# A change to a kernel

A Trainium2 kernel in raw Bass. Each change is traced through the code before it is run; then its result is given, and at the end why.

## The inputs

From the reference program:

~~~python
kernel_name = 'mk_flamingo_gated_d2_seqx_r2_9564f7'
~~~

The reference program's inputs, by name, type and shape:

~~~text
x: float32 [2, 1024, 512]
ctx_512: float32 [2, 2048, 256]
g_xattn: float32 [2]
g_ffn: float32 [2]
L0_xattn_Wk: float32 [512, 512]
L0_xattn_bk: float32 [512]
L0_xattn_Wq: float32 [512, 512]
L0_xattn_bq: float32 [512]
L0_xattn_Wv: float32 [512, 512]
L0_xattn_bv: float32 [512]
L0_xattn_Wck: float32 [256, 512]
L0_xattn_bck: float32 [512]
L0_xattn_Wcq: float32 [512, 512]
L0_xattn_bcq: float32 [512]
L0_xattn_Wcv: float32 [256, 512]
L0_xattn_bcv: float32 [512]
L0_xattn_Wp: float32 [512, 512]
L0_xattn_bp: float32 [512]
L0_ffn_Ws: float32 [512, 8]
L0_ffn_bs: float32 [8]
L0_ffn_W1: float32 [8, 512, 2048]
L0_ffn_b1: float32 [8, 2048]
L0_ffn_W2: float32 [8, 2048, 512]
L0_ffn_b2: float32 [8, 512]
L1_xattn_Wq: float32 [512, 512]
L1_xattn_bq: float32 [512]
L1_xattn_Wk: float32 [256, 512]
L1_xattn_bk: float32 [512]
L1_xattn_Wv: float32 [256, 512]
L1_xattn_bv: float32 [512]
L1_xattn_Wo: float32 [512, 512]
L1_xattn_bo: float32 [512]
L1_ffn_Wr: float32 [512, 8]
L1_ffn_W1: float32 [8, 512, 2048]
L1_ffn_b1: float32 [8, 2048]
L1_ffn_W2: float32 [8, 2048, 512]
L1_ffn_b2: float32 [8, 512]
~~~

## The kernel

This version passes the check below. Parts that the changes do not touch are left out, as marked.

~~~python
from contextlib import ExitStack
import concourse.bass as bass
import numpy as np
from concourse import mybir
F32 = mybir.dt.float32
F32R = mybir.dt.float32r
BF16 = mybir.dt.bfloat16
FP16 = mybir.dt.float16
I32 = mybir.dt.int32
ALU = mybir.AluOpType
ACT = mybir.ActivationFunctionType
AX = mybir.AxisListType
P = 128
B, T, D = 2, 1024, 512
TC, CC = 2048, 256
HEADS, HD = 16, 32
GH = P // HD
NG = HEADS // GH
UNITS = B * NG
BLK = 512
# ... lines 21 to 24 left out
SCALE = float(np.float32(1.0 / np.sqrt(HD)))
# ... lines 26 to 28 left out
class Phase:
# ... lines 30 to 34 left out
    def __exit__(self, *what):
        if self.sems and what[0] is None and self.name != "keep":
# ... lines 37 to 42 left out
    def sb(self, name, shape, dtype=F32):
        return self.stack.enter_context(self.nc.sbuf_tensor(f"{self.name}_{name}", shape, dtype))
    def ps(self, name, shape=(P, BLK), dtype=F32):
        return self.stack.enter_context(self.nc.psum_tensor(f"{self.name}_{name}", list(shape), dtype))
    def sem(self, name):
        self.sems.append(self.stack.enter_context(self.nc.semaphore(f"{self.name}_{name}")))
        return self.sems[-1]
def constants(nc, keep, g_xattn, g_ffn):
    c = {"keep": keep}
    for name, shape, dtype in (("ident", [P, P], F32), ("identr", [P, P], F32R), ("onesf", [P, P], F32),
                               ("onesb", [P, P], BF16), ("lowerb", [P, P], BF16), ("maskq", [P, P], F32R),
                               ("maskk", [P, P], F32R), ("gates", [P, 4], F32), ("tanhg", [P, 4], F32),
                               ("slot", [P, BLK], FP16), ("eps", [P, 1], F32)):
        c[name] = keep.sb(name, shape, dtype)
    with Phase(nc, "const") as ph:
# ... lines 58 to 60 left out
        filled, made, loaded, done, ends = (ph.sem(x) for x in ("filled", "made", "loaded", "done", "ends"))
        with nc.Block() as block:
            @block.sync
            def _(sp):
# ... lines 65 to 67 left out
            def _(pool):
# ... lines 69 to 73 left out
                pool.affine_select(out=c["ident"][:, :], in_=zero[:, :], compare_op=ALU.not_equal, fill=1.0,
# ... lines 75 to 82 left out
            def _(dve):
                dve.wait_ge(made, 1)
                dve.tensor_copy(c["identr"][:, :], c["ident"][:, :])
                dve.tensor_copy(c["maskq"][:, :], tri[:, 0, :])
                dve.tensor_copy(c["maskk"][:, :], tri[:, 1, :])
                dve.tensor_copy(c["lowerb"][:, :], tri[:, 2, :])
                dve.tensor_copy(c["onesb"][:, :], c["onesf"][:, :])
                dve.tensor_copy(c["slot"][:, :], sloti[:, :]).then_inc(done, 1)
                dve.wait_ge(done, 1)
            @block.scalar
            def _(act):
# ... lines 94 to 97 left out
def project(nc, name, c, src, tokens, width, norm, rows_out, cols_out):
    C, NT, J = width // P, BLK // P, tokens // BLK
    units = 4 * (len(rows_out) + len(cols_out))
    n_rows = 4 * len(rows_out)
    RING = 4
# ... lines 103 to 105 left out
    with Phase(nc, name) as ph:
# ... lines 107 to 110 left out
        xin = ph.sb("xin", [P, NT, width])
        xn = ph.sb("xn", [P, NT, width]) if norm else xin
# ... lines 113 to 120 left out
        bank = [ph.ps(f"bank{n}") for n in range(RING)]
        turn = [ph.ps(f"turn{n}") for n in range(2)]
# ... lines 123 to 131 left out
        before = [sum(stores[q] for q in range(k % RING, k, RING)) for k in range(units)]
# ... lines 133 to 139 left out
        with nc.Block() as block:
            @block.sync
            def _(sp):
                for s in range(RING):
                    sp.sem_inc(stored[s], 1)
                for n, (w, bias, _) in enumerate(rows_out + cols_out):
# ... lines 146 to 175 left out
            def _(pool):
                pool.dma_start(xin[:, :, :], src[0:BLK, :].rearrange("(t p) d -> p t d", p=P)).then_inc(x_in, DMA)
                with pool.Fori(1, B * J) as i:
                    pool.wait_ge(x_used, i)
                    pool.sem_inc(x_asked, 1)
# ... lines 181 to 183 left out
            def _(pe):
                def turn_tokens(i):
                    pe.wait_ge(normed, i + 1)
                    for ch in range(C):
                        pe.wait_ge(xT_ready, i * C + (ch + 1))
                        for t in range(NT):
                            mm = pe.transpose(turn[ch % 2][:, t * P:(t + 1) * P], xn[:, t, ch * P:(ch + 1) * P],
                                              c["ident"][:, :])
                        mm.then_inc(turned, 1)
                def body(i, par, last):
                    pe.wait_ge(xT_ready, i * C + (C + 2))
                    for k in range(units):
                        if k == TURN_AT and not last:
# ... lines 197 to 203 left out
                        for ch in range(C):
                            for w, x in ((wH, xH), (wH, xL), (wL, xH)):
                                w, x = w[k // 4][:, ch, :], x[par][:, ch, :]
                                if k < n_rows:
                                    w = w[:, part]
                                    mm = pe.matmul(bank[k % RING][:, :], w, x, start=n == 0, stop=n == 3 * C - 1)
                                else:
                                    x = x[:, part]
                                    mm = pe.matmul(bank[k % RING][:, :], x, w, start=n == 0, stop=n == 3 * C - 1)
                                n += 1
                        mm.then_inc(product, 1)
                pe.sem_inc(product, 1)
# ... lines 216 to 218 left out
            def _(act):
# ... lines 220 to 229 left out
                def body(i, par, last):
                    for k in range(units):
                        if k == NORM_AT and not last:
                            deviation(i + 1)
                        if k == TURN_AT and not last:
# ... lines 235 to 250 left out
            def _(dve):
                dve.sem_inc(evacuated, RING)
                dve.sem_inc(xT_ready, 2)
                links = 2 if norm else 0
                def prepare(i, first=False):
                    dve.wait_ge(x_in, i * DMA + DMA)
                    if norm:
# ... lines 258 to 261 left out
                        dve.sem_inc(stats_ready, 1)
# ... lines 263 to 270 left out
                        for t in range(NT):
                            op = dve.tensor_scalar(xn[:, t, :], xin[:, t, :], mv[:, t, 0:1], rstd[:, t:t + 1],
                                                   ALU.subtract, ALU.mult)
                        op.then_inc(normed, 1)
                        dve.wait_ge(normed, i + 1)
                        dve.sem_inc(x_used, 1)
                    else:
                        dve.sem_inc(normed, 1)
                def turned_low(i, par):
# ... lines 280 to 283 left out
                    if not norm:
                        dve.sem_inc(x_used, 1)
                def body(i, par, last):
                    rows = 0
                    for k in range(units):
                        if k == NORM_AT and not last:
                            prepare(i + 1)
                        if k == TURN_AT and not last:
# ... lines 292 to 314 left out
class Job:
    def __init__(self, kind, buf, keys, causal):
        self.kind, self.buf, self.keys, self.causal = kind, buf, keys, causal
        self.kb = keys // P
        self.steps = []
        for qb in range(T // BLK):
            n = min(self.kb, (qb + 1) * BLK // P) if causal else self.kb
            whole = qb * BLK // P + 1 if causal else n
            self.steps += [(qb, kb, max(0, kb * P - qb * BLK) if causal else 0, kb == n - 1,
                            n > 4 and (kb == 0 or kb % 2 == 1) and kb < min(n - 2, whole)) for kb in range(n)]
        self.maxima = []
        for qt in range(T // P):
            n = (qt + 1) * P if causal else keys
            self.maxima += [(qt, h, part, min(BLK, n - part * BLK)) for h in range(GH)
                            for part in range((n + BLK - 1) // BLK)]
    def groups(self):
        out = []
        for m, (qt, h, part, _) in enumerate(self.maxima):
            if part % 2:
                out[-1].append(m)
            else:
                out.append([m])
        return out
    def adds(self, n):
        return sum(x[4] and x[1] > 0 for x in self.steps[:n])
    def gathers(self, n):
        return sum(x[4] and x[1] == 0 for x in self.steps[:n])
    def pooled_block(self, s):
        return any(x[4] for x in self.steps if x[0] == self.steps[s][0])
    def first_sum(self, s):
        return all(x[4] for x in self.steps[:s] if x[0] == self.steps[s][0])
def timetable(b_job, a_job, late):
    if b_job is None:
        return [("group", n) for n in range(len(a_job.groups()))] + [("top",), ("rows",)]
    SCORE, FOUR, REDUCE, FIXED, DIVISION, SIGNAL = 0.43, 1.83, 1.04, 60, 4500, 200
# ... lines 350 to 379 stand in the diff
                    events.append(("top",))
                    rows_at = k + 6
            if k == rows_at:
                events.append(("rows",))
        if not todo or rows_at and rows_at <= end + 6:
            return events
    raise AssertionError("the maxima find no place")
def attention(nc, name, c, jobs, body, repeats, sources, yT, ring=2):
    bufs = sorted({j.buf for j in jobs})
    size = {b: next(j for j in jobs if j.buf == b).keys for b in bufs}
    LOADS = 8
    with Phase(nc, name) as ph:
        KS = {b: ph.sb(f"keys{b}", [P, GH, size[b]], F32R) for b in bufs}
        QS = {b: ph.sb(f"queries{b}", [P, GH, T], F32R) for b in bufs}
        VS = {b: ph.sb(f"values{b}", [P, size[b] // P, P]) for b in bufs}
        RING = ring
        probs = ph.sb("probs", [P, RING, GH, BLK])
        psums = ph.sb("psums", [P, GH, BLK])
        pooled_sum, gathered = ph.sem("pooled_sum"), ph.sem("gathered")
        y = ph.sb("y", [P, T])
        numer = ph.sb("numer", [P, BLK])
        denom = ph.sb("denom", [P, BLK])
        parts = {k: ph.sb(f"parts{k}", [P, GH * T // P, size[b] // BLK])
# ... lines 403 to 410 stand in the diff
        (scored, exped, valued, max_ready, max_read, top_ready, row_ready, row_set, normed, y_stored, inverted,
         ones_set, cleared) = (
            ph.sem(x) for x in ("scored", "exped", "valued", "max_ready", "max_read", "top_ready", "row_ready",
                                "row_set", "normed", "y_stored", "inverted", "ones_set", "cleared"))
# ... lines 415 to 421 stand in the diff
            a = jobs[w + 1] if w + 1 < len(jobs) else None
            b = jobs[w] if w >= 0 else None
            late = 0
            if b is not None and a is not None:
                late = 9 if (w >= 1 and jobs[w - 1].buf == a.buf) else 1
            windows.append((w, b, a, timetable(b, a, late)))
        def counts(w_list):
# ... lines 429 to 435 stand in the diff
                n["qblocks"] += T // BLK if b else 0
                n["stores"] += 1 if b else 0
# ... lines 438 to 444 stand in the diff
        def run(eng, emit):
            emit(windows[0], 0, counts([]))
            with eng.Fori(0, repeats) as i:
                for k in range(body):
                    emit(windows[1 + k], i, counts(windows[:1 + k]))
            for k in range(1 + repeats * body, len(windows)):
                before = counts(windows[:k])
                emit(windows[k], repeats, {x: before[x] - repeats * per[x] for x in before})
        def uses(w):
            job = jobs[w]
            k = sum(1 for q in jobs[:w] if q.buf == job.buf)
            r = sum(1 for q in jobs[:body] if q.buf == job.buf)
            return (k, r) if w < repeats * body else (k - repeats * r, r)
        def unit(w):
            r = sum(1 for q in jobs[:body] if q.kind == jobs[w].kind)
            k = sum(1 for q in jobs[:w] if q.kind == jobs[w].kind)
            return (k, r) if w < repeats * body else (k - repeats * r, r)
        with nc.Block() as block:
            @block.sync
            def _(sp):
                def load(w, i, ahead, top_unit=None):
                    job = jobs[w]
                    queries, keys, values = sources[job.kind]
                    k, r = unit(w)
                    u = i * r + (k + ahead)
                    if top_unit is not None:
                        u = nc.s_assert_within(u, 0, top_unit)
                    done = loaded[job.buf]
                    for row, half in ((0, 0), (1, 1), (2, 0)):
                        sp.dma_start(KS[job.buf][row * HD:(row + 1) * HD, :, :].bitcast(F32),
                                     keys[bass.ds(u, 1), :, half, :].rearrange("u (h d) n -> (u d) h n", d=HD)
                                     ).then_inc(done, DMA)
                    for row, half in ((0, 0), (1, 0), (2, 1)):
                        sp.dma_start(QS[job.buf][row * HD:(row + 1) * HD, :, :].bitcast(F32),
                                     queries[bass.ds(u, 1), :, half, :].rearrange("u (h d) n -> (u d) h n", d=HD)
                                     ).then_inc(done, DMA)
                    for half in range(2):
                        t = job.kb // 2
                        sp.dma_start(VS[job.buf][:, half * t:(half + 1) * t, :],
                                     values[bass.ds(u, 1), half * t * P:(half + 1) * t * P, :]
                                     .rearrange("u (t p) f -> p (u t) f", p=P)).then_inc(done, DMA)
                sp.sem_inc(row_set, 1)
                sp.sem_inc(y_stored, 1)
                for b in bufs:
                    load(next(w for w, j in enumerate(jobs) if j.buf == b), 0, 0)
                def emit(window, i, n):
                    w, b, a, _ = window
                    if a is not None:
                        sp.wait_ge(row_ready, i * per["rows"] + (n["rows"] + 1))
                        for h in range(GH):
                            sp.dma_start(QS[a.buf][3 * HD:3 * HD + 1, h, :].bitcast(F32)
                                         .rearrange("o (t q) -> o t q", q=P),
                                         topT[h * (T // P):(h + 1) * (T // P), :].bitcast(F32)
                                         ).then_inc(row_set, DMA)
                    if b is not None:
                        sp.wait_ge(normed, i * per["qblocks"] + (n["qblocks"] + T // BLK + 1))
                        k, r = unit(w)
                        sp.dma_start(yT[bass.ds(i * r + k, 1), :, :].rearrange("u p n -> (u p) n"), y[:, :]
                                     ).then_inc(y_stored, DMA)
                    later = [q for q in range(w + 1, len(jobs)) if b is not None and jobs[q].buf == b.buf]
                    if later:
                        sp.wait_ge(valued, i * per["steps"] + (n["steps"] + RING + len(b.steps)))
                        ahead = sum(1 for z in jobs[w:later[0]] if z.kind == b.kind)
                        if w < body and (repeats - 1) * body + later[0] >= len(jobs):
                            sp.sem_inc(buffer_free, 1)
                            with sp.If(i < repeats - 1):
                                load(w, i, ahead, len([q for q in jobs if q.kind == b.kind]) - 1)
                        else:
                            load(w, i, ahead)
                run(sp, emit)
                sp.wait_ge(y_stored, 1 + DMA * len(jobs))
            @block.gpsimd
            def _(pool):
                for b in bufs:
                    op = pool.memset(KS[b][3 * HD:3 * HD + 1, :, :].bitcast(F32), 1.0)
                    op.then_inc(ones_set, 1)
                pool.sem_inc(pooled_sum, 1)
                def emit(window, i, n):
                    _, b, _, _ = window
                    for s, (qb, kb, n0, last, pooled) in enumerate(b.steps if b else []):
                        if not pooled or kb == 0:
                            continue
                        k = n["adds"] + b.adds(s)
                        if kb == 1:
# ... lines 529 to 535 stand in the diff
                                               probs[:, (n["steps"] + s) % RING, heads, :], ALU.add
                                               ).then_inc(pooled_sum, 1)
                run(pool, emit)
            @block.tensor
            def _(pe):
                pe.sem_inc(valued, RING)
                def emit(window, i, n):
                    w, b, a, events = window
                    if b is not None:
                        pe.wait_ge(row_set, i * (GH * DMA * per["rows"]) + (GH * DMA * n["rows"] + 1))
                    steps, maxima, qblocks = n["steps"], n["maxima"], n["qblocks"]
                    a_waited = False
                    def row_scores(out, m):
                        qt, h, part, cols = a.maxima[m]
                        mm = pe.matmul(out[:, 0:cols], QS[a.buf][0:3 * HD, h, qt * P:(qt + 1) * P],
                                       KS[a.buf][0:3 * HD, h, part * BLK:part * BLK + cols],
                                       start=True, stop=True)
                        if a.causal and part * BLK + cols == (qt + 1) * P:
                            mm = pe.matmul(out[:, cols - P:cols], c["identr"][:, :], c["maskq"][:, :],
                                           start=False, stop=True, skip_group_check=True)
                        return mm
                    for event in events:
# ... lines 558 to 575 stand in the diff
                                pe.wait_ge(loaded[a.buf], i * (LOADS * DMA * r) + LOADS * DMA * (k + 1))
                                a_waited = True
# ... lines 578 to 584 stand in the diff
                                pe.wait_ge(loaded[a.buf], LOADS * DMA)
# ... lines 586 to 605 stand in the diff
                                right = psums if pooled and kb == 0 else probs[:, (steps + s) % RING]
                            elif event[0] == "sums":
                                acc, first, right = den, b.first_sum(s), probs[:, (steps + s) % RING]
                            else:
                                k = n["adds"] + b.adds(s)
                                pe.wait_ge(pooled_sum, i * (2 * per["adds"]) + (2 * k + 1))
                                acc, first, right = den, False, psums
                            for h in range(GH):
                                left = VS[b.buf][:, kb, h * HD:(h + 1) * HD] if event[0] == "values" else ones
                                start = 0 if event[0] == "gathered sums" else n0
                                mm = pe.matmul(acc[h * HD:(h + 1) * HD, start:], left, right[:, h, start:],
                                               start=first, stop=last and event[0] != "gathered sums",
                                               skip_group_check=True)
                            if event[0] == "gathered sums":
                                mm.then_inc(gathered, 1)
                            elif event[0] == "sums" or pooled:
                                mm.then_inc(valued, 1)
                    if b is None:
                        pe.wait_ge(ones_set, len(bufs))
# ... lines 625 to 631 stand in the diff
                    steps = n["steps"]
                    for event in events:
                        if event[0] == "sums" and b.steps[event[1]][3]:
                            s = event[1]
                            q = n["qblocks"] + b.steps[s][0]
# ... lines 637 to 645 stand in the diff
                            out = psums
                        else:
# ... lines 648 to 662 stand in the diff
                    if any(j.causal for j in jobs if j.kind == kind):
                        dve.memset(tile[:, :, :], -3e38).then_inc(cleared, 1)
                        dve.wait_ge(cleared, 1)
                def emit(window, i, n):
                    w, b, a, events = window
                    maxima = n["maxima"]
                    for event in events:
                        if event[0] == "max":
                            qt, h, part, cols = a.maxima[event[1]]
# ... lines 672 to 678 stand in the diff
                            ms = a.groups()[g]
                            if all(a.maxima[m][3] == BLK for m in ms):
                                ms = [ms]
                            for k, m in enumerate(ms):
# ... lines 683 to 706 stand in the diff
                            out = y[:, qb * BLK:(qb + 1) * BLK]
                            q = n["qblocks"] + qb
                            dve.wait_ge(valued, i * per["steps"] + (n["steps"] + s + 1 + RING))
                            dve.tensor_copy(numer[:, :], pv[:, :]).then_inc(drained, 1)
                            dve.wait_ge(drained, i * (2 * per["qblocks"]) + (2 * q + 3))
                            dve.reciprocal(denom[:, :], denom[:, :]).then_inc(inverted, 1)
                            dve.wait_ge(inverted, i * per["qblocks"] + (q + 1))
                            dve.wait_ge(y_stored, i * (DMA * per["stores"]) + (DMA * n["stores"] + 1))
                            dve.tensor_tensor(out, numer[:, :], denom[:, :], ALU.mult).then_inc(normed, 1)
                            dve.wait_ge(normed, i * per["qblocks"] + (q + 2))
                run(dve, emit)
def out_stage(nc, name, c, yT, w_out, b_out, gate, res, dst, xn_dst, w_router, b_router, logits):
    C, NT, J = D // P, BLK // P, T // BLK
    with Phase(nc, name) as ph:
        wo = ph.sb("wo", [P, C, D])
        bo = ph.sb("bo", [P, D])
        wr = ph.sb("wr", [P, C, E])
        br = ph.sb("br", [P, E])
        yin = [ph.sb(f"yin{n}", [P, C, BLK]) for n in range(len(yT))]
        yt = ph.sb("yt", [P, C, BLK]) if len(yT) > 1 else yin[0]
        y_ready = ph.sem("y_ready")
        xres = ph.sb("xres", [P, NT, D])
        xnew = ph.sb("xnew", [P, NT, D])
        tmp = ph.sb("tmp", [P, NT, D])
        xn = ph.sb("xn", [P, NT, D])
        xT = ph.sb("xT", [P, C, BLK])
# ... lines 733 to 736 left out
        bank = [ph.ps(f"bank{n}") for n in range(4)]
        turn = [ph.ps(f"turn{n}") for n in range(2)]
        lg = ph.ps("lg", (P, NT, E))
# ... lines 740 to 745 left out
        n_weights = 4 if b_router is not None else 3
        BLOCKS = B * J
        with nc.Block() as block:
            @block.sync
            def _(sp):
# ... lines 751 to 753 left out
                if b_router is not None:
# ... lines 755 to 779 left out
            def _(pe):
                pe.wait_ge(weights, DMA * n_weights)
                def products(i, first=False):
# ... lines 783 to 788 left out
                    for t in range(NT):
                        for ch in range(C):
                            mm = pe.matmul(bank[t][:, :], yt[:, ch, t * P:(t + 1) * P], wo[:, ch, :],
                                           start=ch == 0, stop=ch == C - 1)
                        mm.then_inc(product, 1)
                def scores(i):
                    pe.wait_ge(xn_ready, i)
                    for ch in range(C):
                        pe.wait_ge(xT_ready, i * C - C + ch + 1)
                        for t in range(NT):
                            mm = pe.transpose(turn[ch % 2][:, t * P:(t + 1) * P], xn[:, t, ch * P:(ch + 1) * P],
                                              c["ident"][:, :])
                        mm.then_inc(turned, 1)
                    pe.wait_ge(xT_ready, i * C + 2)
                    pe.wait_ge(copied, i)
                    for t in range(NT):
                        for ch in range(C):
                            mm = pe.matmul(lg[:, t, :], xT[:, ch, t * P:(t + 1) * P], wr[:, ch, :],
                                           start=ch == 0, stop=ch == C - 1)
                    mm.then_inc(routed, 1)
                products(0, True)
                with pe.Fori(1, BLOCKS) as i:
                    products(i)
                    scores(i)
                scores(BLOCKS)
            @block.scalar
            def _(act):
# ... lines 816 to 819 left out
            def _(dve):
                dve.sem_inc(xT_ready, 2)
                dve.sem_inc(copied, 1)
                if b_router is None:
# ... lines 824 to 838 left out
                def residual_and_norm(i, first=False):
# ... lines 840 to 843 left out
                    dve.scalar_tensor_tensor(out=xnew[:, :, :], in0=tmp[:, :, :], scalar=gate, in1=xres[:, :, :],
                                             op0=ALU.mult, op1=ALU.add).then_inc(sum_ready, 1)
# ... lines 846 to 850 left out
                    dve.sem_inc(cleared, 1)
# ... lines 852 to 859 left out
                    for t in range(NT):
                        op = dve.tensor_scalar(xn[:, t, :], xnew[:, t, :], mv[:, t, 0:1], rstd[:, t:t + 1],
                                               ALU.subtract, ALU.mult)
# ... lines 863 to 884 left out
def route(nc, name, c, logits, k, gate, index, weight):
# ... lines 886 to 888 left out
    with Phase(nc, name) as ph:
# ... lines 890 to 909 left out
        tot = ph.ps("tot", (P, 4, E))
        pre = ph.ps("pre", (P, NTILE, E))
        col = ph.ps("col", (P, NTILE, E))
        lists = ph.ps("lists", (P, E, ST, NV))
# ... lines 914 to 919 left out
        with nc.Block() as block:
            @block.gpsimd
            def _(pool):
# ... lines 923 to 926 left out
            def _(act):
# ... lines 928 to 930 left out
            def _(pe):
# ... lines 932 to 941 left out
                for e in range(E):
                    pe.wait_ge(hot_ready, e + 1)
                    for st in range(ST):
                        for t in range(NTILE):
                            mm = pe.matmul(lists[:, e, st, :], hot[:, e % 2, t, st * P:(st + 1) * P],
                                           rec[:, t, e, :], start=t == 0, stop=t == NTILE - 1)
                    mm.then_inc(hot_used, 1)
            @block.vector
            def _(dve):
# ... lines 951 to 955 left out
                link(dve.tensor_reduce(red[:, :], logits[:, :, :], AX.X, ALU.max))
# ... lines 957 to 959 left out
                link(dve.tensor_reduce(red[:, :], prob[:, :, :], AX.X, ALU.add))
                link(dve.reciprocal(inv[:, :], red[:, :]))
                link(dve.tensor_tensor(prob[:, :, :], prob[:, :, :], over_experts(inv[:, :]), ALU.mult))
                dve.wait_ge(numbered, 1)
                for n in range(ROUNDS):
                    dve.tensor_scalar(digits[:, n, :, :], digit[:, :, :], float(4 ** (ROUNDS - 1 - n)), None,
                                      ALU.mult)
                link(dve.memset(kth[:, :], 0))
                for n in range(ROUNDS):
# ... lines 969 to 974 left out
                    with nc.allow_low_precision("small whole numbers"):
                        dve.tensor_reduce(count[:, :, :], above[:, :, :, :].rearrange("p j t e -> p j e t"),
                                          AX.X, ALU.add).then_inc(counted, 1)
                    dve.wait_ge(summed, n + 1)
                    link(dve.scalar_tensor_tensor(out=passed[:, :, :], in0=tot[:, :, :], scalar=float(k),
                                                  in1=cand[:, :, :].bitcast(F32), op0=ALU.is_ge, op1=ALU.mult))
                    link(dve.tensor_reduce(kth[:, :].bitcast(F32), passed[:, :, :].rearrange("p j e -> p e j"),
                                           AX.X, ALU.max))
# ... lines 983 to 985 left out
                with nc.allow_low_precision("small whole numbers"):
                    dve.tensor_reduce(count[:, 0, :], ge[:, :, :].rearrange("p t e -> p e t"),
                                      AX.X, ALU.add).then_inc(counted, 1)
                dve.wait_ge(summed, ROUNDS + 1)
                link(dve.tensor_scalar(need[:, :], tot[:, 0, :], -1.0, float(k), ALU.mult, ALU.add))
                def ranks(mask, n):
# ... lines 992 to 995 left out
                    while by < NTILE:
# ... lines 997 to 1004 left out
                link(dve.tensor_tensor(sel[:, :, :], sel[:, :, :], eq[:, :, :], ALU.mult))
# ... lines 1006 to 1008 left out
                link(dve.tensor_tensor(pos[:, :, :], pos[:, :, :], sel[:, :, :], ALU.mult))
# ... lines 1010 to 1026 left out
                link(dve.tensor_scalar(tokf[:, :, :], got[:, :, :, 1], float(P), None, ALU.mult))
# ... lines 1028 to 1030 left out
                link(dve.tensor_scalar(weight[:, :, :], wf[:, :, :], gate, None, ALU.mult))
def experts(nc, name, c, xn, acc, index, weight, k, w1, b1, w2, b2, gelu):
    ST, C = k // P, D // P
    UP = 2 if ST > 2 else 4
# ... lines 1035 to 1037 left out
    RING, GF = 4, 2 * BLK // k
    AHEAD = RING - 1
    TURNS = {HALF + 1: range(0, C // 2), HALF + 2: range(C // 2, C)}
    with Phase(nc, name) as ph:
# ... lines 1042 to 1058 left out
        up = [ph.ps(f"up{n}") for n in range(UP)]
        down = [ph.ps(f"down{n}") for n in range(ST)]
        turn = [ph.ps(f"turn{n}") for n in range(2)]
# ... lines 1062 to 1067 left out
        gathered, scattered = (c["keep"].sem(f"{name}_{x}") for x in ("gathered", "scattered"))
# ... lines 1069 to 1072 left out
        def ahead(e, m, last):
            if m + AHEAD < CHUNKS:
                return e, m + AHEAD
            return (None, None) if last else (e + 1, m + AHEAD - CHUNKS)
        with nc.Block() as block:
            @block.sync
            def _(sp):
# ... lines 1080 to 1096 left out
            def _(pool):
                pool.sem_inc(added, 1)
                def gather(e, first=False):
# ... lines 1100 to 1102 left out
                    pool.sem_inc(asked, 1)
                    for st in range(ST):
                        pool.indirect_dma_start(xg[:, st, :], None, xn,
                                                bass.IndirectOffsetOnAxis(ap=idx[:, st:st + 1], axis=0),
                                                compute_op=ALU.bypass).then_inc(gathered, DMA)
                def body(e, last):
                    if not last:
                        gather(e + 1)
                    for st in range(ST):
                        pool.wait_ge(y_ready, e * ST + (st + 1))
                        pool.sem_inc(asked, 1)
# ... lines 1114 to 1116 left out
                        pool.sem_inc(added, 1)
# ... lines 1118 to 1120 left out
            def _(pe):
                def turn_tokens(e, chs=range(C)):
                    pe.wait_ge(gathered, e * (ST * DMA) + ST * DMA)
                    for ch in chs:
                        pe.wait_ge(xT_ready, e * C + (ch + 1))
                        for st in range(ST):
                            mm = pe.transpose(turn[ch % 2][:, st * P:(st + 1) * P], xg[:, st, ch * P:(ch + 1) * P],
                                              c["ident"][:, :])
                        mm.then_inc(turned, 1)
                def body(e, last):
                    pe.wait_ge(xT_ready, e * C + (C + 2))
                    for m in range(CHUNKS):
                        pe.wait_ge(low_made, e * CHUNKS + (m + 1 + RING))
                        high, low = wH[:, m % RING, :], wL[:, m % RING, :]
                        if m < HALF:
                            for f in range(PART):
# ... lines 1137 to 1139 left out
                                for ch in range(C):
                                    cols = slice(ch * BLK + f * P, ch * BLK + (f + 1) * P)
                                    for w, x in ((high, xH), (high, xL), (low, xH)):
                                        mm = pe.matmul(up[ft % UP][:, 0:k], w[:, cols], x[:, ch, :],
                                                       start=n == 0, stop=n == 3 * C - 1)
                                        n += 1
                                mm.then_inc(raised, 1)
                            continue
                        if m in TURNS and not last:
                            turn_tokens(e + 1, TURNS[m])
                        pe.wait_ge(h_ready, e * FT + ((m - HALF + 1) * PART + GF))
                        for st in range(ST):
                            if m == HALF:
                                pe.wait_ge(down_read, e * ST + (st + 1))
                            for f in range(PART):
                                ft = (m - HALF) * PART + f
                                cols = slice(f * BLK, (f + 1) * BLK)
                                for n, (h, w) in enumerate(((hH, high), (hH, low), (hL, high))):
                                    mm = pe.matmul(down[st][:, :], h[:, ft, st * P:(st + 1) * P], w[:, cols],
                                                   start=ft == 0 and n == 0, stop=ft == FT - 1 and n == 2)
                            if m == CHUNKS - 1:
                                mm.then_inc(summed, 1)
                        if m < CHUNKS - 1:
                            mm.then_inc(lowered, 1)
                pe.wait_ge(b1_in, DMA)
                pe.transpose(up[0][:, 0:P], b1n, c["ident"][:, :]).then_inc(b1_turned, 1)
# ... lines 1166 to 1169 left out
            def _(act):
                act.sem_inc(gelued, UP)
                act.sem_inc(lowered, HALF - 1)
                act.sem_inc(summed, 1)
# ... lines 1174 to 1188 left out
                def body(e, last):
                    for m in range(CHUNKS):
                        if m in TURNS and not last:
                            turned_high(e + 1, TURNS[m])
                        split = ahead(e, m, last)
                        if split[0] is not None:
# ... lines 1195 to 1208 left out
            def _(dve):
                dve.sem_inc(xT_ready, 2)
                dve.sem_inc(down_read, ST)
                dve.sem_inc(low_made, RING)
                dve.sem_inc(h_ready, GF)
                def take_index(e, first=False):
                    if not first:
                        dve.wait_ge(gathered, e * (ST * DMA))
# ... lines 1217 to 1227 left out
                def body(e, last):
                    for m in range(CHUNKS):
                        if m in TURNS and not last:
                            turned_low(e + 1, TURNS[m])
                        split = ahead(e, m, last)
                        if split[0] is not None:
# ... lines 1234 to 1244 left out
                        if m == 0 and not last:
# ... lines 1246 to 1248 left out
                    for st in range(ST):
# ... lines 1250 to 1253 left out
                        dve.tensor_scalar(yo[:, st, :], tmp[:, st % 2, :], wgt[:, st:st + 1], None, ALU.mult
# ... lines 1255 to 1262 left out
def program(nc, x, ctx_512, g_xattn, g_ffn, L0_xattn_Wk, L0_xattn_bk, L0_xattn_Wq, L0_xattn_bq, L0_xattn_Wv,
# ... lines 1264 to 1270 left out
    def scratch(name, *shape):
        return nc.dram_tensor(name, shape, F32).ap()
# ... lines 1273 to 1314 left out
def kernel(**inputs):
# ... lines 1316 to 1321 left out
    for name in INPUTS:
        a = _np.ascontiguousarray(inputs[name])
        arrays[f"in_{name}_dram"] = a
        args.append(nc.dram_tensor(f"in_{name}_dram", a.shape, _mybir.dt.from_np(a.dtype),
                                   kind="ExternalInput").ap())
    args.append(nc.dram_tensor("out_0_dram", (B, T, D), _mybir.dt.float32, kind="ExternalOutput").ap())
# ... lines 1328 to 1330 left out
~~~

## The check

Each version is built for the chip and then run in the instruction-level simulator with its race detector on. The run must end, and the outputs must be finite and agree with the reference within bounds. A version can fail by a data race, a semaphore race, a deadlock, NaN or inf, wrong values, a read of memory that it has not written, or a refusal by the build. The simulator fills memory that was never written with NaN and refuses most reads of bytes that still belong to an earlier tile.

## Change 1, to the kernel above

~~~diff
--- before.py
+++ after.py
@@ -350,30 +350,30 @@
     n = len(b_job.steps)
     places = []
     for s in range(n + 1):
+        if s and b_job.steps[s - 1][3] and b_job.pooled_block(s - 1):
+            places.append(("gathered sums", s - 1, FOUR * BLK))
         if s < n:
             cols = BLK - b_job.steps[s][2]
             places += [("scores", s, h, SCORE * cols) for h in range(GH)]
         if s:
-            cols, last, pooled = BLK - b_job.steps[s - 1][2], b_job.steps[s - 1][3], b_job.steps[s - 1][4]
-            if last and not b_job.first_sum(s - 1) and b_job.pooled_block(s - 1):
-                places.append(("gathered sums", s - 1, FOUR * BLK))
+            cols, pooled = BLK - b_job.steps[s - 1][2], b_job.steps[s - 1][4]
             places.append(("values", s - 1, FOUR * cols))
             if not pooled:
                 places.append(("sums", s - 1, FOUR * cols))
     todo = a_job.maxima if a_job else []
     end = len(places) - 22
     for ahead in range(0, 2000, 50):
-        events, done, now, reduced, rows_at = [], 0, 0.0, [0.0, float(DIVISION)], None
+        events, done, now, reduced, rows_at = [], 0, 0.0, [0.0, 0.0, float(DIVISION)], None
         for k, place in enumerate(places):
             events.append(place[:-1])
             now += place[-1]
             if place[0] == "sums" and b_job.steps[place[1]][3]:
                 reduced.append(max(now, reduced[-1]) + DIVISION)
             if done < len(todo) and place[1] >= late:
-                while done < len(todo) and reduced[-2] + SIGNAL <= now + ahead:
+                while done < len(todo) and reduced[-3] + SIGNAL <= now + ahead:
                     cols = todo[done][3]
-                    now = max(now, reduced[-2] + SIGNAL) + SCORE * cols
-                    reduced.append(max(now + SIGNAL, reduced[-1]) + REDUCE * cols + FIXED)
+                    now = max(now, reduced[-3] + SIGNAL) + SCORE * cols
+                    reduced.append(max(now + 2 * SIGNAL, reduced[-1]) + REDUCE * cols + FIXED)
                     events.append(("max", done))
                     done += 1
                 if done == len(todo):
@@ -403,8 +403,9 @@
                  for k, b in {j.kind: j.buf for j in jobs}.items()}
         top = ph.sb("top", [P, GH * T // P])
         topT = ph.sb("topT", [GH * T // P, P], F32R)
-        sc = [ph.ps(f"scores{n}", (P, 2, BLK)) for n in range(2)]
-        mx = [ph.ps(f"max{n}") for n in range(2)]
+        BANKS = 3
+        sc = ph.ps("scores", (P, BANKS, BLK))
+        mx = ph.ps("max", (P, BANKS, BLK))
         pv = ph.ps("pv")
         den = ph.ps("den")
         loaded = {b: ph.sem(f"loaded{b}") for b in bufs}
@@ -415,7 +416,6 @@
         group_ready, group_read = ph.sem("group_ready"), ph.sem("group_read")
         drained = ph.sem("drained")
         buffer_free = ph.sem("buffer_free")
-        ROWS = 2
         RB = GH * T // P
         windows = []
         for w in range(-1, len(jobs)):
@@ -429,7 +429,7 @@
             n = dict(steps=0, maxima=0, rows=0, qblocks=0, stores=0, adds=0, gathers=0)
             for _, b, a, _ in w_list:
                 n["steps"] += len(b.steps) if b else 0
-                n["maxima"] += len(a.maxima) * (b is not None) + ROWS if a else 0
+                n["maxima"] += len(a.maxima) * (b is not None) + 1 if a else 0
                 n["rows"] += 1 if a else 0
                 n["adds"] += b.adds(len(b.steps)) if b else 0
                 n["gathers"] += b.gathers(len(b.steps)) if b else 0
@@ -438,7 +438,7 @@
             return n
         in_body = windows[1:1 + body]
         per = counts(in_body)
-        assert per["maxima"] % 2 == 0 and per["steps"] % RING == 0
+        assert per["maxima"] % BANKS == 0 and per["steps"] % RING == 0 and GH * per["steps"] % BANKS == 0
         for k in range(1, repeats):
             later = windows[1 + k * body:1 + (k + 1) * body]
             assert [x[3] for x in later] == [x[3] for x in in_body]
@@ -529,7 +529,8 @@
                             pool.wait_ge(valued, i * per["steps"] + (n["steps"] + s + RING))
                         for pr in range(2):
                             heads = slice(2 * pr, 2 * pr + 2)
-                            pool.wait_ge(exped, i * (2 * per["steps"]) + (2 * (n["steps"] + s) + pr + 3))
+                            pool.wait_ge(exped, i * (GH * per["steps"]) +
+                                         (GH * (n["steps"] + s) + 2 * pr + 2 + BANKS))
                             if kb > 1:
                                 pool.wait_ge(pooled_sum, i * (2 * per["adds"]) + (2 * k + pr))
                             pool.tensor_tensor(psums[:, heads, :], psums[:, heads, :],
@@ -558,18 +559,17 @@
                         if event[0] == "scores":
                             _, s, h = event
                             qb, kb, n0, _, _ = b.steps[s]
-                            pr, hh = h // 2, h % 2
-                            if hh == 0:
-                                pe.wait_ge(exped, i * (2 * per["steps"]) + (2 * (steps + s) + pr + 1))
+                            item = GH * (steps + s) + h
+                            out = sc[:, item % BANKS, :]
+                            pe.wait_ge(exped, i * (GH * per["steps"]) + (item + 1))
                             diag = b.causal and kb * P >= qb * BLK
-                            mm = pe.matmul(sc[pr][:, hh, n0:], KS[b.buf][0:3 * HD + 1, h, kb * P:(kb + 1) * P],
+                            mm = pe.matmul(out[:, n0:], KS[b.buf][0:3 * HD + 1, h, kb * P:(kb + 1) * P],
                                            QS[b.buf][0:3 * HD + 1, h, qb * BLK + n0:(qb + 1) * BLK],
                                            start=True, stop=True)
                             if diag:
-                                mm = pe.matmul(sc[pr][:, hh, n0:n0 + P], c["identr"][:, :], c["maskk"][:, :],
+                                mm = pe.matmul(out[:, n0:n0 + P], c["identr"][:, :], c["maskk"][:, :],
                                                start=False, stop=True, skip_group_check=True)
-                            if hh == 1:
-                                mm.then_inc(scored, 1)
+                            mm.then_inc(scored, 1)
                         elif event[0] == "max":
                             if not a_waited:
                                 k, r = uses(w + 1)
@@ -578,7 +578,7 @@
                             m = event[1]
                             item = maxima + m
                             pe.wait_ge(max_read, i * per["maxima"] + (item + 1))
-                            row_scores(mx[item % 2], m).then_inc(max_ready, 1)
+                            row_scores(mx[:, item % BANKS, :], m).then_inc(max_ready, 1)
                         elif event[0] == "group":
                             g = event[1]
                             if g == 0:
@@ -586,20 +586,20 @@
                             if g >= 2:
                                 pe.wait_ge(group_read, g - 1)
                             for n_bank, m in enumerate(a.groups()[g]):
-                                mm = row_scores(sc[g % 2][:, n_bank, :], m)
+                                mm = row_scores((sc, mx)[g % 2][:, n_bank, :], m)
                             mm.then_inc(group_ready, 1)
                         elif event[0] == "rows":
                             item = maxima + len(a.maxima) * (b is not None)
                             pe.wait_ge(max_read, i * per["maxima"] + (item + 1))
                             pe.wait_ge(top_ready, i * per["rows"] + (n["rows"] + 1))
-                            pe.transpose(mx[item % 2][0:RB, 0:P], top[:, :], c["ident"][:, :]
-                                         ).then_inc(max_ready, ROWS)
+                            pe.transpose(mx[0:RB, item % BANKS, 0:P], top[:, :], c["ident"][:, :]
+                                         ).then_inc(max_ready, 1)
                         elif event[0] in ("values", "sums", "gathered sums"):
                             s = event[1]
                             qb, kb, n0, last, pooled = b.steps[s]
                             ones = c["onesf"][:, 0:HD]
                             if event[0] == "values":
-                                pe.wait_ge(exped, i * (2 * per["steps"]) + (2 * (steps + s) + 4))
+                                pe.wait_ge(exped, i * (GH * per["steps"]) + (GH * (steps + s + 1) + BANKS))
                                 if kb == 0:
                                     pe.wait_ge(drained, i * (2 * per["qblocks"]) + (2 * (qblocks + qb) + 1))
                                 acc, first = pv, kb == 0
@@ -625,7 +625,7 @@
                 run(pe, emit)
             @block.scalar
             def _(act):
-                act.sem_inc(exped, 2)
+                act.sem_inc(exped, BANKS)
                 act.sem_inc(gathered, 1)
                 def emit(window, i, n):
                     w, b, _, events = window
@@ -637,9 +637,9 @@
                             act.wait_ge(normed, i * per["qblocks"] + (q + 1))
                             act.wait_ge(valued, i * per["steps"] + (steps + s + 1 + RING))
                             act.activation(denom[:, :], den[:, :], ACT.Copy).then_inc(drained, 1)
-                        if event[0] != "scores" or event[2] % 2 == 0:
+                        if event[0] != "scores":
                             continue
-                        s, pr = event[1], event[2] // 2
+                        _, s, h = event
                         _, kb, n0, _, pooled = b.steps[s]
                         if pooled and kb == 0:
                             act.wait_ge(gathered, i * per["gathers"] + (n["gathers"] + b.gathers(s) + 1))
@@ -648,15 +648,16 @@
                             act.wait_ge(valued, i * per["steps"] + (steps + s + 1))
                             if s >= RING and b.steps[s - RING][4] and b.steps[s - RING][1] > 0:
                                 k = n["adds"] + b.adds(s - RING)
-                                act.wait_ge(pooled_sum, i * (2 * per["adds"]) + (2 * k + pr + 2))
+                                act.wait_ge(pooled_sum, i * (2 * per["adds"]) + (2 * k + h // 2 + 2))
                             out = probs[:, (steps + s) % RING]
-                        act.wait_ge(scored, i * (2 * per["steps"]) + (2 * (steps + s) + pr + 1))
-                        act.activation(out[:, 2 * pr:2 * pr + 2, n0:], sc[pr][:, :, n0:],
+                        item = GH * (steps + s) + h
+                        act.wait_ge(scored, i * (GH * per["steps"]) + (item + 1))
+                        act.activation(out[:, h, n0:], sc[:, item % BANKS, n0:],
                                        ACT.Exp, scale=SCALE).then_inc(exped, 1)
                 run(act, emit)
             @block.vector
             def _(dve):
-                dve.sem_inc(max_read, 2)
+                dve.sem_inc(max_read, BANKS)
                 dve.sem_inc(drained, 1)
                 dve.sem_inc(normed, 1)
                 for kind, tile in parts.items():
@@ -672,7 +673,7 @@
                             item = maxima + event[1]
                             dve.wait_ge(max_ready, i * per["maxima"] + (item + 1))
                             dve.tensor_reduce(parts[a.kind][:, h * (T // P) + qt, part:part + 1],
-                                              mx[item % 2][:, 0:cols], AX.X, ALU.max).then_inc(max_read, 1)
+                                              mx[:, item % BANKS, 0:cols], AX.X, ALU.max).then_inc(max_read, 1)
                         elif event[0] == "group":
                             g = event[1]
                             dve.wait_ge(group_ready, g + 1)
@@ -683,24 +684,24 @@
                                 first, width = (m[0], len(m)) if isinstance(m, list) else (m, 1)
                                 qt, h, part, cols = a.maxima[first]
                                 op = dve.tensor_reduce(parts[a.kind][:, h * (T // P) + qt, part:part + width],
-                                                       sc[g % 2][:, k:k + width, 0:cols], AX.X, ALU.max)
+                                                       (sc, mx)[g % 2][:, k:k + width, 0:cols], AX.X, ALU.max)
                             op.then_inc(group_read, 1)
                         elif event[0] == "top" and b is None:
                             dve.wait_ge(group_read, len(a.groups()))
                             dve.tensor_reduce(top[:, :], parts[a.kind][:, :, :], AX.X, ALU.max
                                               ).then_inc(top_ready, 1)
                         elif event[0] == "top":
-                            dve.wait_ge(max_read, i * per["maxima"] + (maxima + len(a.maxima) + 2))
+                            dve.wait_ge(max_read, i * per["maxima"] + (maxima + len(a.maxima) + BANKS))
                             dve.tensor_reduce(top[:, :], parts[a.kind][:, :, :], AX.X, ALU.max
                                               ).then_inc(top_ready, 1)
                         elif event[0] == "rows":
                             item = maxima + len(a.maxima) * (b is not None)
                             dve.wait_ge(max_ready, i * per["maxima"] + (item + 1))
                             dve.wait_ge(row_set, i * (GH * DMA * per["rows"]) + (GH * DMA * n["rows"] + 1))
-                            dve.tensor_scalar(topT[:, :], mx[item % 2][0:RB, 0:P], -1.0, None, ALU.mult
+                            dve.tensor_scalar(topT[:, :], mx[0:RB, item % BANKS, 0:P], -1.0, None, ALU.mult
                                               ).then_inc(row_ready, 1)
                             dve.wait_ge(row_ready, i * per["rows"] + (n["rows"] + 1))
-                            dve.sem_inc(max_read, ROWS)
+                            dve.sem_inc(max_read, 1)
                         elif event[0] == "sums" and b.steps[event[1]][3]:
                             s = event[1]
                             qb = b.steps[s][0]
~~~

### Trace

1. Hunks in order.
 - `timetable`: "gathered sums" moves in front of step s's scores and loses its `first_sum` term; `reduced` gains an entry and is read at `[-3]`.
 - PSUM: `sc` and `mx` become one 3-bank tensor each.
 - `ROWS` goes; `n["maxima"]` counts 1 for the rows item; the assert asks for multiples of 3.
 - Pool's `exped` wait is counted per head.
 - PE: scores use `sc` bank `item % 3` and signal each head; max, group and rows use the new `sc` and `mx` banks; the scores and values waits on `exped` are re-counted.
 - ACT: one exp per head; `exped` is seeded with 3.
 - DVE: `max_read` is seeded with 3; the reads of `mx`, the group reads, the top wait and the rows increment follow.

2. PSUM space. `sc` is (P, 3, 512) fp32, three banks of 2 KiB; `mx` is the same; `pv` and `den` take one each. 3+3+1+1 = 8, and the old sum was 4+2+2 = 8. The Trainium skill's PSUM page gives 8 banks per partition, so all are taken and none is exceeded. A matmul writes at most `out[:, n0:]`, 512 columns in one bank. Closed.

3. Scores against exp. PE waits `exped >= item + 1` with seed 3. Items 0, 1, 2 need 1, 2, 3 and go at once. Item 3 (step 0, head 3) goes to bank 0 and needs 4, which is the exp of item 0, the last reader of bank 0. Item 47, the last of twelve steps, goes to bank 2 and needs 48, the exp of item 44, also bank 2. ACT waits `scored >= item + 1`, and PE increments it on the last matmul of each head, after the mask matmul on a diagonal step. Both sides use `item % BANKS`. PE may write one bank while ACT reads another, which the collision rule (per bank and quadrant) permits.

4. Does the bank index survive the loop? `item` omits `i * GH * per["steps"]`, so that product must be a multiple of 3, which the new assert demands. In the tail `before[x] - repeats * per[x]` removes a multiple of 3 as well. Nothing shifts as long as the assert holds; whether it holds is step 10.

5. The other readers of `exped`. Values of step s wait `GH*(steps+s+1)+3`: for s = 0 that is 7, seed plus four exps. Pool, pair 0 at step 1: 4+0+2+3 = 9, the seed plus six exps, so heads 0 and 1 of step 1 are done; pair 1 needs 11, all eight. Probs reuse on ACT: `2*k + h//2 + 2` gives 2 for heads 0, 1 and 3 for heads 2, 3 with `pooled_sum` seeded at 1, so the pool read of that pair has ended. Each head repeats the wait, so no exp slips by. All counts agree.

6. Three banks for four heads: can step s's head 3 lock up? It waits for the exp of head 0 of step s. If that step is a pooled kb = 0 behind a pooled block of the same job, its exp first waits `gathered`, which PE increments in "gathered sums" of that previous block. With the old order those matmuls came after all four scores, and PE would have stood at head 3 for ever. The new order puts "gathered sums" of s-1 before the scores of s, so the signal is already issued. For an ordinary step the exp waits `valued >= steps+s+1`, i.e. step s-RING, whose values and sums stand earlier in `places`. No cycle remains.

7. Is the earlier "gathered sums" sound? It waits `pooled_sum >= 2*k + 1`, with k all adds before the last step; those need exps of steps whose scores are already issued. It accumulates with `first = False` into `den`, so `den` must already be started. Pooled steps require `kb < min(n-2, whole)`, so step n-2 is never pooled and its "sums" stands before; for n = 8 causal, pooled kb are 0, 1, 3 and kb 2 starts `den`. That also shows that the dropped `not first_sum` term was always true in a pooled block. The values read of `psums` at kb = 0 is older on PE. The next exp into `psums` waits `gathered`, signalled on the last head's matmul, and the skill's TensorE page says matmuls complete in program order. Closed. The last block's copy is emitted at s = n, before its values, likewise.

8. The maxima ring. `max_read` is seeded 3; item m waits m+1, so item 3 (bank 0) needs the read of item 0. In window -1 the rows item is item 0: PE waits `max_read >= 1` and `top_ready`, and transposes into `mx[0:32, 0, 0:128]`. Bank 0 was also used by the odd groups there; DVE's top waits for all `group_read` first, so those reads are over. DVE waits `max_ready >= 1`, writes `topT`, waits `row_ready`, then `sem_inc(max_read, 1)`, giving 4. Window 0's first max is item 1, bank 1, needing 2. Its old group read is ordered by the same `top_ready`, as are the first scores into `sc` banks 0 and 1. Item 3 returns to bank 0 and needs 4, the rows increment. A self window with 48 maxima has items 1..48; top waits `1 + 48 + 3 = 52`: seed 3, rows 1, reads 48. Exact. The rows item 49 then waits 50 and is met. Could the sequencer's increment overtake a reduce's? Top already waited for every reduce, so no two increments mingle.

9. Groups and operands. `(sc, mx)[g % 2][:, n_bank, :]` uses at most two banks since `groups` pairs parts; group g waits `group_read >= g - 1`, the read of g-2 on the same tensor. The reduce reads `[:, k:k+width, 0:cols]`, one PSUM input, which VectorE may take. ACT reads `sc[:, bank, n0:]` and writes SBUF fp32. `top` and `parts` are untouched. Legal.

10. The assert. A causal job with 1024 keys has per head 4·1 + 4·2 = 12 maxima, 48 in all, plus 1 = 49; its steps are 4 + 8 = 12. A job with 2048 keys has 128 + 1 = 129 maxima and 32 steps. So 49 is 1 mod 3 and 4·32 = 128 is 2 mod 3: the body must hold each kind in multiples of three, else the build stops. The calls with `body` and `repeats` are left out. A printed hint: the later windows must have equal timetables, and `late` is 1 at w = 0 but 9 at w = body if `jobs[body-1].buf == jobs[body+1].buf`. Two alternating buffers with body 2 and repeats above 1 would therefore already be at odds with it, whereas three buffers with body 3 satisfy it. Three causal jobs give 147 maxima and 36 steps, both divisible by 3. The hint favours the assert holding but does not prove it.

11. `timetable` search. `reduced` starts with three entries, so `[-3]` exists, and a deeper ring frees a place sooner. "The maxima find no place" is less likely than before. `place[1]` of a gathered entry is still a step number. PE, ACT and DVE walk the same event list, and every wait refers to an earlier entry, so the new placement adds no cycle.

12. Weighing. No count or bank disagrees. The riskiest new access is head 3's score write into a three-bank ring while the exp of head 0 may wait on `gathered`; the moved `places.append(("gathered sums", ...))` closes it. What is left is the divisibility assert with unseen arguments, which would be a build refusal. The forecast is a pass.

Verdict before the run: it passes the check (chance of passing: 77 in 100).

### Result

The version passed the check.

## Why change 1 passed

A near version deadlocked:

~~~text
DeadlockException: Deadlock detected!
simulate(): machine quiescent with 8 timeline(s) still parked — deadlock:
  Core 0: PE waits for ACT, ACT waits for PE.
  The program has branches, so an instruction said to be still to come may never run.
  Core 0: PE is stuck at I-9956 (Matmult, kernel.py:566): cross0_exped (Sem179) is 67 and must be >= 68. ACT I-14379 (Activation, kernel.py:655) adds 1 on each pass of its loop, and ACT is stuck in that loop at I-14789; 639 more instructions would add to it.
[cut]
~~~

From that version to this one:

~~~diff
--- before.py
+++ after.py
@@ -351,11 +351,11 @@
     places = []
     for s in range(n + 1):
+        if s and b_job.steps[s - 1][3] and b_job.pooled_block(s - 1):
+            places.append(("gathered sums", s - 1, FOUR * BLK))
         if s < n:
             cols = BLK - b_job.steps[s][2]
             places += [("scores", s, h, SCORE * cols) for h in range(GH)]
         if s:
-            cols, last, pooled = BLK - b_job.steps[s - 1][2], b_job.steps[s - 1][3], b_job.steps[s - 1][4]
-            if last and not b_job.first_sum(s - 1) and b_job.pooled_block(s - 1):
-                places.append(("gathered sums", s - 1, FOUR * BLK))
+            cols, pooled = BLK - b_job.steps[s - 1][2], b_job.steps[s - 1][4]
             places.append(("values", s - 1, FOUR * cols))
             if not pooled:
~~~

The place most likely to break is the score write of a block's first step. With three banks, head 3 waits `exped >= item + 1`, which is the exp of head 0 of the same step. When that step is pooled with `kb == 0`, ACT first waits for `gathered`, and PE raises `gathered` only in the "gathered sums" event. The rule comes from the code: PE issues events in list order, so that event must stand before head 3's score.

The near version had it after `places += [("scores", s, h, SCORE * cols) for h in range(GH)]`. Its message fits exactly: 67 = 3 seeded + 64 exps, i.e. sixteen steps of four heads, one block of a 2048-key job. The wait for 68 is item 67, head 3 of step 16. It needs the exp of item 64. The message names the engines and the stuck Matmult, but not ACT's semaphore; by the printed code it is `gathered`, since PE issued item 64's score before item 67's, so ACT's `scored` wait is met.

This version appends "gathered sums" for `s - 1` before those scores, so the signal is already on its way. In the kernel before the change, `sc` held four banks in two pairs. Pair 0 and pair 1 of a step waited only for the previous step's exps, so all four scores could issue and PE still reached the late "gathered sums".

On a chip. No chip run of this version is shown, and a pass in the simulator leaves that open.

The trace in hindsight. The forecast was right. Step 6 decided it: it names head 3, the `gathered` wait and the old order, which the near version's run confirms. Step 7 rightly shows that the dropped `first_sum` term changes nothing.

One step overstates. Step 11: "every wait refers to an earlier entry"; several are met by the same entry, such as ACT's `scored` wait, met by the score of that very event. The conclusion stands. The other numbers recount correctly: 9 and 11 for Pool, 52 for top, 50 for rows, 49 and 129 maxima.

Step 10 rested on left-out calls, and step 11's "less likely than before" was a guess; the pass settles that neither the divisibility assert nor the search fails.

To carry over. When a ring gets fewer slots than the items one step issues, check whether an item now waits for a consumer of the same step, and whether everything that consumer awaits is issued earlier on the producer's queue.
